# A change to a kernel

A Trainium2 kernel in raw Bass. Each change is traced through the code before it is run; then its result is given, and at the end why.

## The inputs

The reference program's inputs, by name, type and shape:

~~~text
x: float32 [6250, 256]
src: int32 [200000]
dst: int32 [200000]
L0_gnn_Wk: float32 [256, 256]
L0_gnn_bk: float32 [256]
L0_gnn_Wq: float32 [256, 256]
L0_gnn_bq: float32 [256]
L0_gnn_Wv: float32 [256, 256]
L0_gnn_bv: float32 [256]
L0_gnn_Wa: float32 [256, 256]
L0_gnn_ba: float32 [256]
L0_gnn_rel_att: float32 [8, 32, 32]
L0_gnn_rel_msg: float32 [8, 32, 32]
L0_gnn_rel_pri: float32 [8]
L0_gnn_skip: float32 []
L0_mix_kln_weight: float32 [8, 1, 32]
L0_mix_kln_bias: float32 [8, 1, 32]
L0_mix_vln_weight: float32 [8, 1, 32]
L0_mix_vln_bias: float32 [8, 1, 32]
L0_ffn_Wg: float32 [256, 8]
L0_ffn_bg: float32 [8]
L0_ffn_W1: float32 [8, 256, 1024]
L0_ffn_b1: float32 [8, 1024]
L0_ffn_W2: float32 [8, 1024, 256]
L0_ffn_b2: float32 [8, 256]
~~~

## The kernel

This version passes the check below. Parts that the changes do not touch are left out, as marked.

~~~python
from contextlib import ExitStack
import concourse.bass as bass
from concourse import mybir
F32 = mybir.dt.float32
I32 = mybir.dt.int32
U32 = mybir.dt.uint32
ALU = mybir.AluOpType
ACT = mybir.ActivationFunctionType
X = mybir.AxisListType.X
P = 128
N = 6250
E = 200000
D = 256
H = 8
DK = D // H
HALVES = D // P
NT = 50
RT = -(-N // P)
NP = NT * P
SLOTS = 8
GROUPS = 8
FAST = SLOTS * GROUPS
UNROLL = 3
BLOCKS = 13
EROWS = BLOCKS * P
SCHED = 512
SKIP = 65536.0
PASSES = -(-RT * GROUPS // UNROLL)
NEG = -1.0e30
LN_EPS = 1e-5
NE = 8
HID = 1024
HC = HID // P
TOK = 2 * P
PJ = 9
ATT = 30
SPL = 12
FFN = 12
def bcast(ap, dims):
    return ap.to_broadcast(dims)
def build(nc, a, out):
    kvd = nc.dram_tensor("kv_table", (NP, 2 * D), F32, kind="Internal").ap()
    xntd = nc.dram_tensor("xn_transposed", (NT, P, D), F32, kind="Internal").ap()
    aggd = nc.dram_tensor("aggregated", (NT, P, D), F32, kind="Internal").ap()
    rpd = nc.dram_tensor("row_pointers", ((NT + 1) * P, 1), I32, kind="Internal").ap()
    schedd = nc.dram_tensor("schedule", (SCHED, 1), I32, kind="Internal").ap()
    with ExitStack() as root:
        root.enter_context(nc.allow_non_contiguous_dma(reason="columns of a few thousand entries, once"))
        def sb(ctx, name, shape, dt=F32):
            return ctx.enter_context(nc.sbuf_tensor(name, shape, dt))
        def pb(ctx, name, shape, dt=F32):
            return ctx.enter_context(nc.psum_tensor(name, shape, dt))
        def sem(name):
            return root.enter_context(nc.semaphore(name))
        ident = sb(root, "ident", [P, P])
        ones = sb(root, "ones", [P, P])
        a_fold = sb(root, "a_fold", [P, HALVES, D])
        mix_w = sb(root, "mix_w", [P, HALVES, P])
        aba = sb(root, "aba", [P, D])
# ... lines 60 to 77 left out
        bias = sb(pro, "bias", [P, 3 * D])
# ... lines 79 to 175 left out
        w1 = sb(root, "w1", [P, NE, HALVES, HID])
        w2 = sb(root, "w2", [P, NE, HC, D])
        wg = sb(root, "wg", [P, HALVES, NE])
        b1 = sb(root, "b1", [P, NE * HC])
        b1r = sb(root, "b1r", [NE * HC, P])
        b2 = sb(root, "b2", [NE, D])
        bgb = sb(root, "bgb", [P, NE])
        iotae = sb(root, "iotae", [P, NE])
        fx = sb(root, "fx", [P, 2, D])
        fxnt = sb(root, "fxnt", [P, 2, HALVES, P])
        fagg = sb(root, "fagg", [P, 2, D])
        faggt = sb(root, "faggt", [P, 2, HALVES, P])
        x2 = sb(root, "x2", [P, 2, D])
        x3 = sb(root, "x3", [P, 2, D])
        x3t = sb(root, "x3t", [P, HALVES, TOK])
        fst = sb(root, "fst", [P, 2, 6])
        fmv = sb(root, "fmv", [P, 2, 2])
        frs = sb(root, "frs", [P, 2, 1])
        lg = sb(root, "lg", [P, 2, NE])
        top = sb(root, "top", [P, 2, 8])
        topi = sb(root, "topi", [P, 2, 8], U32)
        topf = sb(root, "topf", [P, 2, 8])
        gw = sb(root, "gw", [P, 2, 4])
        wd = sb(root, "wd", [P, 2, NE])
        wd2 = sb(root, "wd2", [P, 2, NE])
        wdt = sb(root, "wdt", [NE, 2, P])
        hid = sb(root, "hid", [P, 2, HC, TOK])
        ffn_ps = ExitStack()
        ps_h = pb(ffn_ps, "ps_h", [P, 4, 2, TOK])
        ps_y = pb(ffn_ps, "ps_y", [P, 2, 2, D])
        ps_a = pb(ffn_ps, "ps_a", [P, 2, D])
        ps_b = pb(ffn_ps, "ps_b", [P, 512])
        names = """pool_const w_in small_in first_in dve_pre dve_prj dve_att dve_pjl dve_attl dve_spt dve_spl dve_ffl ffn_step dve_step act_pre pe_pre
# ... lines 209 to 213 left out
            w_ffn w_ffns fx_in fagg_in fxn_in agt_ps agt_sb res_ps var2 std2 x3_ready x3_ps x3_sb gate_ps gate_d gate_e gate_n wd_ready wdt_ps wdt_sb
            b2_ps h_ps h_sb y_ps y_used out_ready outd in_free b1_ps ffn_const""".split()
        S = {n: sem(n) for n in names}
# ... lines 217 to 220 left out
        def chain(eng, s, i=0, per=0, first=0):
            n = [0]
            def link(ins, carry=False):
                n[0] += 1
                ins.then_inc(s, 1)
                eng.wait_ge(s, i * per + first + n[0])
                if carry:
                    eng.sem_inc(S["dve_step"], 1)
            link.n = n
            return link
# ... lines 231 to 233 left out
        def gather(pool, dst_ap, table, idx_ap, bound, s):
            pool.indirect_dma_start(out=dst_ap, out_offset=None, in_=table,
                                    in_offset=bass.IndirectOffsetOnAxis(ap=idx_ap, axis=0),
                                    bounds_check=bound, oob_is_err=False).then_inc(s, 16)
        def pool_wait(pool, s, value):
            pool.wait_ge(s, value)
            pool.sem_inc(S["pool_step"], 1)
        @block.sync
        def _(sp):
# ... lines 243 to 279 left out
            sp.sem_inc(S["agg_ready"], 1)
            sp.dma_start(wg[:, :, :], a["L0_ffn_Wg"].rearrange("(c p) n -> p c n", p=P)).then_inc(S["w_ffns"], 16)
            sp.dma_start(b1r[:, :], a["L0_ffn_b1"].rearrange("e (c p) -> (e c) p", p=P)).then_inc(S["w_ffns"], 16)
            sp.dma_start(b2[:, :], a["L0_ffn_b2"]).then_inc(S["w_ffns"], 16)
            sp.dma_start(bgb[:, :], a["L0_ffn_bg"].partition_broadcast(P)).then_inc(S["w_ffns"], 16)
            for e in range(NE):
                sp.dma_start(w1[:, e], a["L0_ffn_W1"][e].rearrange("(c p) n -> p c n", p=P)).then_inc(S["w_ffn"], 16)
                sp.dma_start(w2[:, e], a["L0_ffn_W2"][e].rearrange("(c p) n -> p c n", p=P)).then_inc(S["w_ffn"], 16)
            sp.sem_inc(S["x2_free"], 1)
            def load(i):
                sp.dma_start(fagg[:, :, :], aggd[bass.ds(2 * i, 2)].rearrange("t p f -> p t f")).then_inc(S["fx_in"], 16)
                sp.dma_start(fxnt[:, :, :, :], xntd[bass.ds(2 * i, 2)].rearrange("t p (c f) -> p t c f", c=HALVES))\
                    .then_inc(S["fx_in"], 16)
                sp.dma_start(fx[:, :, :], a["x"][bass.ds(2 * i * P, TOK), :].rearrange("(t p) f -> p t f", p=P))\
                    .then_inc(S["fx_in"], 16)
            def store(i):
                sp.wait_ge(S["out_ready"], i + 1)
                sp.dma_start(out[bass.ds(2 * i * P, TOK), :].rearrange("(t p) f -> p t f", p=P), x2[:, :, :])\
                    .then_inc(S["outd"], 16)
                sp.wait_ge(S["outd"], 16 * i + 16)
                sp.sem_inc(S["x2_free"], 1)
            load(0)
            with sp.Fori(0, NT // 2 - 1) as i:
                sp.wait_ge(S["in_free"], i + 1)
                load(i + 1)
                store(i)
            store(NT // 2 - 1)
            sp.wait_ge(S["outd"], 16 * (NT // 2))
        @block.gpsimd
        def _(pool):
            g = nc.gpsimd
            g.memset(ident[:, :], 0.0).then_inc(S["pool_const"], 1)
            g.memset(ones[:, :], 1.0).then_inc(S["pool_const"], 1)
            g.memset(rel[:, :, :, :], 0.0).then_inc(S["pool_const"], 1)
# ... lines 314 to 375 left out
            g.iota(topi[:, 0, :], [[1, NE]], base=0, channel_multiplier=0).then_inc(S["ffn_const"], 1)
        @block.tensor
        def _(pe):
# ... lines 379 to 409 left out
            nc.tensor.transpose(ps_small[0:NT, 0:P], deg_f[:, :], ident[:, :]).then_inc(S["pe_pre"], 1)
# ... lines 411 to 467 left out
            pe.wait_ge(S["agg_ready"], 1)
            pe.wait_ge(S["w_ffns"], 64)
            nc.tensor.transpose(ps_b[:, 0:NE * HC], b1r[:, :], ident[0:NE * HC, 0:NE * HC]).then_inc(S["b1_ps"], 1)
            pe.wait_ge(S["w_ffn"], 16 * 2 * NE)
            pe.wait_ge(S["ffn_const"], 2)
            with pe.Fori(0, NT // 2) as i:
                pe.wait_ge(S["fx_in"], 48 * i + 48)
                pe.wait_ge(S["ffn_step"], i + 1)
                for b in range(2):
                    for c in range(HALVES):
                        ins = nc.tensor.transpose(ps_a[:, b, c * P:(c + 1) * P], fagg[:, b, c * P:(c + 1) * P], ident[:, :])
                ins.then_inc(S["agt_ps"], 1)
                pe.wait_ge(S["agt_sb"], i + 1)
                for b in range(2):
                    for c in range(HALVES):
                        mm(ps_a[:, b, :], faggt[:, b, c, :], a_fold[:, c, :], start=(c == 0), stop=False, skip_group_check=True)
                    for c in range(HALVES):
                        ins = mm(ps_a[:, b, c * P:(c + 1) * P], fxnt[:, b, c, :], mix_w[:, c, :], start=False,
                                 stop=(c == 1), skip_group_check=True)
                ins.then_inc(S["res_ps"], 1)
                pe.wait_ge(S["x3_ready"], i + 1)
                for b in range(2):
                    for c in range(HALVES):
                        ins = nc.tensor.transpose(ps_a[:, c, b * P:(b + 1) * P], x3[:, b, c * P:(c + 1) * P], ident[:, :])
                ins.then_inc(S["x3_ps"], 1)
                pe.wait_ge(S["x3_sb"], i + 1)
                for b in range(2):
                    for c in range(HALVES):
                        ins = mm(ps_b[:, 64 + b * NE:64 + (b + 1) * NE], x3t[:, c, b * P:(b + 1) * P], wg[:, c, :],
                                 start=(c == 0), stop=(c == HALVES - 1), skip_group_check=True)
                ins.then_inc(S["gate_ps"], 1)
                def up(e):
                    for q in range(HC // 2):
                        pe.wait_ge(S["h_sb"], 32 * i + 4 * e + q + 1)
                        for j in range(2):
                            c0 = (2 * q + j) * P
                            for c in range(HALVES):
                                ins = mm(ps_h[:, q, j, :], w1[:, e, c, c0:c0 + P], x3t[:, c, :],
                                         start=(c == 0), stop=(c == HALVES - 1), skip_group_check=True)
                        ins.then_inc(S["h_ps"], 1)
                def down(e):
                    pe.wait_ge(S["h_sb"], 32 * i + 4 * (e + 1) + 4)
                    pe.wait_ge(S["y_used"], 8 * i + e + 1)
                    for b in range(2):
                        for c in range(HC):
                            ins = mm(ps_y[:, e % 2, b, :], hid[:, e % 2, c, b * P:(b + 1) * P], w2[:, e, c, :],
                                     start=(c == 0), stop=(c == HC - 1))
                    ins.then_inc(S["y_ps"], 1)
                up(0)
                for e in range(1, NE):
                    up(e)
                    down(e - 1)
                down(NE - 1)
                pe.wait_ge(S["wd_ready"], i + 1)
                for b in range(2):
                    ins = nc.tensor.transpose(ps_b[0:NE, 128 + b * P:128 + (b + 1) * P], wd[:, b, :], ident[:, :])
                ins.then_inc(S["wdt_ps"], 1)
                pe.wait_ge(S["wdt_sb"], i + 1)
                for b in range(2):
                    ins = mm(ps_a[:, b, :], wdt[:, b, :], b2[:, :], start=True, stop=True)
                ins.then_inc(S["b2_ps"], 1)
        @block.scalar
        def _(act):
# ... lines 531 to 573 left out
            act.wait_ge(S["agg_ready"], 1)
            act.wait_ge(S["b1_ps"], 1)
            ac(b1[:, :], ps_b[:, 0:NE * HC], ACT.Copy).then_inc(S["ffn_const"], 1)
            act.wait_ge(S["ffn_const"], 2)
            act.sem_inc(S["h_sb"], 4)
            with act.Fori(0, NT // 2) as i:
                act.wait_ge(S["agt_ps"], i + 1)
                ac(faggt[:, :, :, :], ps_a[:, :, :].rearrange("p b (c f) -> p b c f", c=HALVES), ACT.Copy).then_inc(S["agt_sb"], 1)
                act.wait_ge(S["var2"], i + 1)
                ac(frs[:, :, :], fmv[:, :, 1:2], ACT.Sqrt, bias=eps_ln).then_inc(S["std2"], 1)
                act.wait_ge(S["x3_ps"], i + 1)
                ac(x3t[:, :, :], ps_a[:, :, :], ACT.Copy).then_inc(S["x3_sb"], 1)
                act.wait_ge(S["gate_d"], i + 1)
                ac(gw[:, :, 1:2], gw[:, :, 0:1], ACT.Exp).then_inc(S["gate_e"], 1)
                for e in range(NE):
                    for q in range(HC // 2):
                        act.wait_ge(S["h_ps"], 32 * i + 4 * e + q + 1)
                        if e > 1:
                            act.wait_ge(S["y_ps"], 8 * i + e - 1)
                        for j in range(2):
                            c = 2 * q + j
                            ins = ac(hid[:, e % 2, c, :], ps_h[:, q, j, :], ACT.Gelu, bias=b1[:, e * HC + c:e * HC + c + 1])
                        ins.then_inc(S["h_sb"], 1)
                act.wait_ge(S["wdt_ps"], i + 1)
                ac(wdt[:, :, :], ps_b[0:NE, 128:128 + 2 * P].rearrange("p (b f) -> p b f", b=2), ACT.Copy).then_inc(S["wdt_sb"], 1)
        @block.vector
        def _(dve):
# ... lines 601 to 625 left out
            v.tensor_copy(a_fold[:, :, :], ps_small[:, :].rearrange("p (c n) -> p c n", c=HALVES)).then_inc(S["dve_pre"], 1)
# ... lines 627 to 754 left out
            def column(tab, t, w):
                return tab[:, bass.ds(t, 1), :].rearrange("p a f -> p (a f)")
            def e3(k):
                return ex[k][:, :].rearrange("p (s h) -> p s h", s=SLOTS)
            def heads(ap):
                return ap.rearrange("p (h d) -> p h d", h=H)
# ... lines 761 to 763 left out
            def scores(k):
                return red(ex[k][:, :], prod[:, :].rearrange("p (a d) -> p a d", d=DK), X, ALU.add)
            def mask(k, neg):
                return tt(e3(k), e3(k), bcast(neg.unsqueeze(2), [P, SLOTS, H]), ALU.add)
            def minus_max(k):
                return red(hneg[k][:, :], e3(k).rearrange("p s h -> p h s"), X, ALU.max, negate=True)
            def running(k, t):
                return tt(nmax[k][:, :], hneg[k][:, :], column(m_tab, t, H), ALU.min)
# ... lines 772 to 791 left out
            def tile_of(place):
                return place // GROUPS
# ... lines 794 to 895 left out
            dve.wait_ge(S["ffn_const"], 2)
            dve.wait_ge(S["w_ffns"], 64)
            link(v.tensor_copy(iotae[:, :], topi[:, 0, :]))
            dve.sem_inc(S["y_used"], 2)
            dve.sem_inc(S["ffn_step"], 1)
            with dve.Fori(0, NT // 2) as i:
                ln = chain(dve, S["dve_ffl"], i, FFN)
                dve.wait_ge(S["res_ps"], i + 1)
                dve.wait_ge(S["fx_in"], 48 * i + 48)
                dve.wait_ge(S["x2_free"], i + 1)
                ln(tt(x2[:, :, :], ps_a[:, :, :], fx[:, :, :], ALU.add))
                dve.sem_inc(S["in_free"], 1)
                ln(tt(x2[:, :, :], x2[:, :, :], bcast(aba[:, :].unsqueeze(1), [P, 2, D]), ALU.add))
                for b in pairs:
                    ins = v.bn_stats(fst[:, b, :], x2[:, b, :])
                ln(ins, carry=True)
                v.bn_aggr(fmv[:, 0, :], fst[:, 0, :])
                v.bn_aggr(fmv[:, 1, :], fst[:, 1, :]).then_inc(S["var2"], 1)
                dve.wait_ge(S["std2"], i + 1)
                ln(v.reciprocal(frs[:, :, :], frs[:, :, :]))
                for b in pairs:
                    ins = ts(x3[:, b, :], x2[:, b, :], fmv[:, b, 0:1], frs[:, b, :], ALU.subtract, ALU.mult)
                ins.then_inc(S["x3_ready"], 1)
                dve.wait_ge(S["gate_ps"], i + 1)
                ln(tt(lg[:, :, :], ps_b[:, 64:64 + 2 * NE].rearrange("p (b e) -> p b e", b=2),
                      bcast(bgb[:, :].unsqueeze(1), [P, 2, NE]), ALU.add), carry=True)
                for b in pairs:
                    ins = v.max(top[:, b, :], lg[:, b, :])
                ln(ins, carry=True)
                for b in pairs:
                    v.max_index(topi[:, b, :], top[:, b, :], lg[:, b, :])
                tt(gw[:, :, 0:1], top[:, :, 1:2], top[:, :, 0:1], ALU.subtract).then_inc(S["gate_d"], 1)
                dve.wait_ge(S["gate_d"], i + 1)
                ln(v.tensor_copy(topf[:, :, :], topi[:, :, :]))
                dve.wait_ge(S["gate_e"], i + 1)
                ln(ts(gw[:, :, 2:3], gw[:, :, 1:2], 1.0, None, ALU.add))
                ln(v.reciprocal(gw[:, :, 3:4], gw[:, :, 2:3]))
                ln(tt(gw[:, :, 2:3], gw[:, :, 1:2], gw[:, :, 3:4], ALU.mult))
                for b in pairs:
                    ts(wd[:, b, :], iotae[:, :], topf[:, b, 0:1], gw[:, b, 3:4], ALU.is_equal, ALU.mult)
                    ins = ts(wd2[:, b, :], iotae[:, :], topf[:, b, 1:2], gw[:, b, 2:3], ALU.is_equal, ALU.mult)
                ln(ins)
                tt(wd[:, :, :], wd[:, :, :], wd2[:, :, :], ALU.add).then_inc(S["wd_ready"], 1)
                dve.wait_ge(S["wd_ready"], i + 1)
                for e in range(NE):
                    dve.wait_ge(S["y_ps"], 8 * i + e + 1)
                    for b in pairs:
                        ins = stt(x2[:, b, :], ps_y[:, e % 2, b, :], wd[:, b, e:e + 1], x2[:, b, :], ALU.mult, ALU.add)
                    ins.then_inc(S["y_used"], 1)
                    dve.wait_ge(S["y_used"], 8 * i + e + 3)
                dve.wait_ge(S["b2_ps"], i + 1)
                ln(tt(x2[:, :, :], x2[:, :, :], ps_a[:, :, :], ALU.add))
                dve.sem_inc(S["out_ready"], 1)
                dve.sem_inc(S["ffn_step"], 1)
                assert ln.n[0] == FFN, ln.n[0]
def kernel(**inputs):
    import numpy as np
    import concourse.bacc as bacc
    from concourse.bass_utils import run_bass_kernel_spmd as run
    nc = bacc.Bacc("TRN2", target_bir_lowering=False, num_devices=1)
    arrays = {k: np.ascontiguousarray(v) for k, v in inputs.items()}
    arrays["x"] = np.concatenate([arrays["x"], np.zeros((NP - N, D), arrays["x"].dtype)])
    arrays["src"] = np.concatenate([arrays["src"], np.zeros(FAST, arrays["src"].dtype)]).reshape(-1, 1)
    arrays["dst"] = np.concatenate([arrays["dst"], np.full(EROWS * P - E, 1 << 20, arrays["dst"].dtype)]).reshape(EROWS, P)
    for k in arrays:
        if "ln_" in k:
            arrays[k] = arrays[k].reshape(-1)
    arrays["L0_gnn_skip"] = arrays["L0_gnn_skip"].reshape(1)
    dram = {k: nc.dram_tensor(k, v.shape, mybir.dt.from_np(v.dtype), kind="ExternalInput").ap() for k, v in arrays.items()}
    out = nc.dram_tensor("out", (NP, D), F32, kind="ExternalOutput").ap()
    build(nc, dram, out)
    r = run(nc, [arrays], core_ids=[0])
    return r.results[0]["out"][:N]
~~~

## The check

Each version is built for the chip and then run in the instruction-level simulator with its race detector on. The run must end, and the outputs must be finite and agree with the reference within bounds. A version can fail by a data race, a semaphore race, a deadlock, NaN or inf, wrong values, a read of memory that it has not written, or a refusal by the build. The simulator fills memory that was never written with NaN and refuses most reads of bytes that still belong to an earlier tile. The race detector takes semaphore waits and drains, with what follows from them, as order. Queue order serves between TensorE's matmuls and transposes, except in the row-tile case below; on another engine it does not order a compute instruction's write after an earlier compute instruction's read, whatever the distance. It also counts as data races, when nothing orders them, two engines on one PSUM bank and 32-partition quadrant, reads included; two matmuls from different row tiles of one tiling mode into one bank and quadrant; and two Pool instructions in which different Q7 cores both read or both write the same 16 partitions, the cores being counted from each operand's start partition. A wait on an engine's compute instruction covers its earlier compute instructions. Most reads of SBUF or PSUM bytes last written under another tensor's name are refused, padding included.

## Change 1, to the kernel above

~~~diff
--- before.py
+++ after.py
@@ -32,10 +32,14 @@
 HID = 1024
 HC = HID // P
 TOK = 2 * P
+NB = 5
+CAP = NP
+TILES = -(-2 * NP // TOK) + NE + 2
+TABLE = 64
 PJ = 9
 ATT = 30
 SPL = 12
-FFN = 12
+RTL = 18
 def bcast(ap, dims):
     return ap.to_broadcast(dims)
 def build(nc, a, out):
@@ -43,6 +47,9 @@
     xntd = nc.dram_tensor("xn_transposed", (NT, P, D), F32, kind="Internal").ap()
     aggd = nc.dram_tensor("aggregated", (NT, P, D), F32, kind="Internal").ap()
     rpd = nc.dram_tensor("row_pointers", ((NT + 1) * P, 1), I32, kind="Internal").ap()
+    x2d = nc.dram_tensor("residual", (NP, D), F32, kind="Internal").ap()
+    xsd = nc.dram_tensor("routed_rows", (NE * CAP + TOK, D), F32, kind="Internal").ap()
+    ysd = nc.dram_tensor("expert_rows", (NE * CAP, D), F32, kind="Internal").ap()
     schedd = nc.dram_tensor("schedule", (SCHED, 1), I32, kind="Internal").ap()
     with ExitStack() as root:
         root.enter_context(nc.allow_non_contiguous_dma(reason="columns of a few thousand entries, once"))
@@ -178,41 +185,71 @@
         wg = sb(root, "wg", [P, HALVES, NE])
         b1 = sb(root, "b1", [P, NE * HC])
         b1r = sb(root, "b1r", [NE * HC, P])
-        b2 = sb(root, "b2", [NE, D])
+        b2b = sb(root, "b2b", [P, NE, D])
         bgb = sb(root, "bgb", [P, NE])
+        iota_i = sb(root, "iota_i", [P, NE], I32)
         iotae = sb(root, "iotae", [P, NE])
-        fx = sb(root, "fx", [P, 2, D])
-        fxnt = sb(root, "fxnt", [P, 2, HALVES, P])
-        fagg = sb(root, "fagg", [P, 2, D])
-        faggt = sb(root, "faggt", [P, 2, HALVES, P])
-        x2 = sb(root, "x2", [P, 2, D])
-        x3 = sb(root, "x3", [P, 2, D])
-        x3t = sb(root, "x3t", [P, HALVES, TOK])
-        fst = sb(root, "fst", [P, 2, 6])
-        fmv = sb(root, "fmv", [P, 2, 2])
-        frs = sb(root, "frs", [P, 2, 1])
-        lg = sb(root, "lg", [P, 2, NE])
-        top = sb(root, "top", [P, 2, 8])
-        topi = sb(root, "topi", [P, 2, 8], U32)
-        topf = sb(root, "topf", [P, 2, 8])
-        gw = sb(root, "gw", [P, 2, 4])
-        wd = sb(root, "wd", [P, 2, NE])
-        wd2 = sb(root, "wd2", [P, 2, NE])
-        wdt = sb(root, "wdt", [NE, 2, P])
-        hid = sb(root, "hid", [P, 2, HC, TOK])
-        ffn_ps = ExitStack()
-        ps_h = pb(ffn_ps, "ps_h", [P, 4, 2, TOK])
-        ps_y = pb(ffn_ps, "ps_y", [P, 2, 2, D])
-        ps_a = pb(ffn_ps, "ps_a", [P, 2, D])
-        ps_b = pb(ffn_ps, "ps_b", [P, 512])
-        names = """pool_const w_in small_in first_in dve_pre dve_prj dve_att dve_pjl dve_attl dve_spt dve_spl dve_ffl ffn_step dve_step act_pre pe_pre
+        region = sb(root, "region", [P, NE])
+        below = sb(root, "below", [P, P])
+        zrows = sb(root, "zrows", [P, 2, D])
+        route_w = sb(root, "route_w", [P, NT, 2])
+        route_r = sb(root, "route_r", [P, NT, 2], I32)
+        base = sb(root, "base", [P, NE])
+        tf = sb(root, "tf", [1, 8, NE])
+        ti = sb(root, "ti", [1, 4, NE], I32)
+        fpos_ei = sb(root, "fpos_ei", [1, TABLE], I32)
+        frow = sb(root, "frow", [1, 3, TABLE])
+        trow = sb(root, "trow", [1, TABLE], I32)
+        rt = ExitStack()
+        fx = sb(rt, "fx", [P, NB, D])
+        fxnt = sb(rt, "fxnt", [P, NB, HALVES, P])
+        fagg = sb(rt, "fagg", [P, NB, D])
+        faggt = sb(rt, "faggt", [P, NB, HALVES, P])
+        x2 = sb(rt, "x2", [P, NB, D])
+        x3 = sb(rt, "x3", [P, NB, D])
+        x3t = sb(rt, "x3t", [P, NB, HALVES, P])
+        fst = sb(rt, "fst", [P, NB, 6])
+        fmv = sb(rt, "fmv", [P, NB, 2])
+        frs = sb(rt, "frs", [P, NB, 1])
+        lg = sb(rt, "lg", [P, NB, NE])
+        top = sb(rt, "top", [P, NB, 8])
+        topi = sb(rt, "topi", [P, NB, 8], U32)
+        topf = sb(rt, "topf", [P, NB, 8])
+        gw = sb(rt, "gw", [P, NB, 4])
+        pick = sb(rt, "pick", [P, 2, NB, NE])
+        both = sb(rt, "both", [P, NB, NE])
+        posn = sb(rt, "posn", [P, NB, NE])
+        prow = sb(rt, "prow", [P, 2, NB, NE])
+        rowf = sb(rt, "rowf", [P, 2, NB])
+        rowi = sb(rt, "rowi", [P, 2, NB], I32)
+        rt_ps = ExitStack()
+        ps_r = pb(rt_ps, "ps_r", [P, NB + 1, D])
+        ps_t2 = pb(rt_ps, "ps_t2", [P, NB + 1, D])
+        ps_b = pb(rt_ps, "ps_b", [P, 512])
+        rt_ps.close()
+        rt.close()
+        xp = ExitStack()
+        xs = sb(xp, "xs", [P, 2, D])
+        xst = sb(xp, "xst", [P, HALVES, TOK])
+        hid = sb(xp, "hid", [P, HC, TOK])
+        yst = sb(xp, "yst", [P, 2, D])
+        xp_ps = ExitStack()
+        ps_h = pb(xp_ps, "ps_h", [P, 4, 2, TOK])
+        ps_y = pb(xp_ps, "ps_y", [P, 2, 512])
+        ps_x = pb(xp_ps, "ps_x", [P, 2, D])
+        xp_ps.close()
+        xp.close()
+        cidx = [sb(root, f"cidx{b}", [P, 2], I32) for b in range(2)]
+        cy = [sb(root, f"cy{b}", [P, 2, D]) for b in range(2)]
+        cx = [sb(root, f"cx{b}", [P, D]) for b in range(2)]
+        names = """pool_const w_in small_in first_in dve_pre dve_prj dve_att dve_pjl dve_attl dve_spt dve_spl dve_rtl dve_cbl c_free0 c_free1 cx_in0 cx_in1 cy_in0 cy_in1 cr0 cr1 out0 out1 dve_step act_pre pe_pre
             block_ready rows_in start_ready start_out end_in window_in sched_ready sched_out sched_in prep_done
             tables_ready pool_step pool_ready
             xnt_ready kvst_ready st_free xnt_out kv_out x2_free x_in0 x_in1 x_free var_ready std_ready xn_ready xt_ps hss_ready hstd_ready
             nh_ready proj_ps gram_ps x_loaded prj_stored gram_done mix_ready
             va_ready vb_ready half_summed summed o_idx o_winin o_kvidx o_gath o_sready o_pready o_vready o_sum att_done agg_out agg_ready left
-            w_ffn w_ffns fx_in fagg_in fxn_in agt_ps agt_sb res_ps var2 std2 x3_ready x3_ps x3_sb gate_ps gate_d gate_e gate_n wd_ready wdt_ps wdt_sb
-            b2_ps h_ps h_sb y_ps y_used out_ready outd in_free b1_ps ffn_const""".split()
+            w_ffn w_ffns fx_in in_free agt_ps agt_sb res_ps var2 std2 x3_ready x3_ps x3_sb gate_ps gate_d gate_e both_ready rank_ps rows_ready scattered x2_ready x2_out route_done scat_free
+            tab_ready dve_tab zero_out xs_in xs_free xs_ps xs_sb h_ps h_sb hid_done y_ps y_used y_ready y_out y_free experts_done cx_in cidx_ready cy_in out_ready outd b1_ps b1_sb ffn_const""".split()
         S = {n: sem(n) for n in names}
         idx_ready = [sem(f"idx_ready{k}") for k in range(UNROLL)]
         gathered = [sem(f"gathered{k}") for k in range(UNROLL)]
@@ -280,31 +317,60 @@
             sp.sem_inc(S["agg_ready"], 1)
             sp.dma_start(wg[:, :, :], a["L0_ffn_Wg"].rearrange("(c p) n -> p c n", p=P)).then_inc(S["w_ffns"], 16)
             sp.dma_start(b1r[:, :], a["L0_ffn_b1"].rearrange("e (c p) -> (e c) p", p=P)).then_inc(S["w_ffns"], 16)
-            sp.dma_start(b2[:, :], a["L0_ffn_b2"]).then_inc(S["w_ffns"], 16)
             sp.dma_start(bgb[:, :], a["L0_ffn_bg"].partition_broadcast(P)).then_inc(S["w_ffns"], 16)
+            sp.dma_start(b2b[:, :, :], a["L0_ffn_b2"].partition_broadcast(P)).then_inc(S["w_ffns"], 16)
+            def load(i):
+                sp.dma_start(fagg[:, :, :], aggd[bass.ds(NB * i, NB)].rearrange("t p f -> p t f")).then_inc(S["fx_in"], 16)
+                sp.dma_start(fxnt[:, :, :, :], xntd[bass.ds(NB * i, NB)].rearrange("t p (c f) -> p t c f", c=HALVES))\
+                    .then_inc(S["fx_in"], 16)
+                sp.dma_start(fx[:, :, :], a["x"][bass.ds(NB * P * i, NB * P), :].rearrange("(t p) f -> p t f", p=P))\
+                    .then_inc(S["fx_in"], 16)
+            def store(i):
+                sp.wait_ge(S["x2_ready"], i + 1)
+                sp.dma_start(x2d[bass.ds(NB * P * i, NB * P), :].rearrange("(t p) f -> p t f", p=P), x2[:, :, :])\
+                    .then_inc(S["x2_out"], 16)
+                sp.wait_ge(S["x2_out"], 16 * i + 16)
+                sp.sem_inc(S["x2_free"], 1)
+            sp.sem_inc(S["x2_free"], 1)
+            load(0)
             for e in range(NE):
                 sp.dma_start(w1[:, e], a["L0_ffn_W1"][e].rearrange("(c p) n -> p c n", p=P)).then_inc(S["w_ffn"], 16)
                 sp.dma_start(w2[:, e], a["L0_ffn_W2"][e].rearrange("(c p) n -> p c n", p=P)).then_inc(S["w_ffn"], 16)
-            sp.sem_inc(S["x2_free"], 1)
-            def load(i):
-                sp.dma_start(fagg[:, :, :], aggd[bass.ds(2 * i, 2)].rearrange("t p f -> p t f")).then_inc(S["fx_in"], 16)
-                sp.dma_start(fxnt[:, :, :, :], xntd[bass.ds(2 * i, 2)].rearrange("t p (c f) -> p t c f", c=HALVES))\
-                    .then_inc(S["fx_in"], 16)
-                sp.dma_start(fx[:, :, :], a["x"][bass.ds(2 * i * P, TOK), :].rearrange("(t p) f -> p t f", p=P))\
-                    .then_inc(S["fx_in"], 16)
-            def store(i):
-                sp.wait_ge(S["out_ready"], i + 1)
-                sp.dma_start(out[bass.ds(2 * i * P, TOK), :].rearrange("(t p) f -> p t f", p=P), x2[:, :, :])\
-                    .then_inc(S["outd"], 16)
-                sp.wait_ge(S["outd"], 16 * i + 16)
-                sp.sem_inc(S["x2_free"], 1)
-            load(0)
-            with sp.Fori(0, NT // 2 - 1) as i:
+            with sp.Fori(0, NT // NB - 1) as i:
                 sp.wait_ge(S["in_free"], i + 1)
                 load(i + 1)
                 store(i)
-            store(NT // 2 - 1)
-            sp.wait_ge(S["outd"], 16 * (NT // 2))
+            store(NT // NB - 1)
+            sp.wait_ge(S["tab_ready"], 1)
+            for e in range(NE):
+                row = sp.value_load(ti[0:1, 2, e:e + 1], min_val=0, max_val=NE * CAP)
+                sp.dma_start(xsd[bass.ds(row, TOK), :].rearrange("(b p) f -> p b f", p=P), zrows[:, :, :])\
+                    .then_inc(S["zero_out"], 16)
+            sp.wait_ge(S["zero_out"], 16 * NE)
+            sp.wait_ge(S["route_done"], 3)
+            def tile_row(f):
+                return sp.value_load(trow[0:1, bass.ds(f, 1)], min_val=0, max_val=NE * CAP - TOK)
+            def load_rows(f):
+                sp.wait_ge(S["xs_free"], f + 1)
+                sp.dma_start(xs[:, :, :], xsd[bass.ds(tile_row(f), TOK), :].rearrange("(b p) f -> p b f", p=P))\
+                    .then_inc(S["xs_in"], 16)
+            tiles = sp.value_load(ti[0:1, 3, 0:1], min_val=NE, max_val=TABLE - 1)
+            sp.sem_inc(S["y_free"], 1)
+            load_rows(0)
+            with sp.Fori(0, tiles) as f:
+                load_rows(f + 1)
+                sp.wait_ge(S["y_ready"], f + 1)
+                sp.dma_start(ysd[bass.ds(tile_row(f), TOK), :].rearrange("(b p) f -> p b f", p=P), yst[:, :, :])\
+                    .then_inc(S["y_out"], 16)
+                sp.wait_ge(S["y_out"], 16 * f + 16)
+                sp.sem_inc(S["y_free"], 1)
+            sp.sem_inc(S["experts_done"], 1)
+            with sp.Fori(0, NT // 2) as i:
+                for b in range(2):
+                    sp.wait_ge(S[f"c_free{b}"], i + 1)
+                    sp.dma_start(cx[b][:, :], x2d[bass.ds((2 * i + b) * P, P), :]).then_inc(S[f"cx_in{b}"], 16)
+            sp.wait_ge(S["out0"], 16 * (NT // 2))
+            sp.wait_ge(S["out1"], 16 * (NT // 2))
         @block.gpsimd
         def _(pool):
             g = nc.gpsimd
@@ -373,7 +439,30 @@
                             gather(pool, kv[0][:, s, :], kvd, idx[0][:, s:s + 1], N - 1, S["o_gath"])
             pool.sem_inc(S["left"], 1)
             pool.wait_ge(S["agg_ready"], 1)
-            g.iota(topi[:, 0, :], [[1, NE]], base=0, channel_multiplier=0).then_inc(S["ffn_const"], 1)
+            g.iota(iota_i[:, :], [[1, NE]], base=0, channel_multiplier=0).then_inc(S["ffn_const"], 1)
+            g.iota(fpos_ei[:, :], [[1, TABLE]], base=0, channel_multiplier=0).then_inc(S["ffn_const"], 1)
+            g.memset(zrows[:, :, :], 0.0).then_inc(S["ffn_const"], 1)
+            g.memset(below[:, :], 1.0).then_inc(S["ffn_const"], 1)
+            pool.wait_ge(S["ffn_const"], 4)
+            g.affine_select(out=below[:, :], in_=below[:, :], compare_op=ALU.is_ge, fill=0.0, base=-1,
+                            pattern=[[1, P]], channel_multiplier=-1).then_inc(S["ffn_const"], 1)
+            pool.sem_inc(S["scat_free"], 1)
+            with pool.Fori(0, NT // NB) as i:
+                pool_wait(pool, S["rows_ready"], i + 1)
+                for b in range(NB):
+                    for j in range(2):
+                        pool.indirect_dma_start(out=xsd, out_offset=bass.IndirectOffsetOnAxis(ap=rowi[:, j, b:b + 1], axis=0),
+                                                in_=x3[:, b, :], in_offset=None, bounds_check=NE * CAP - 1,
+                                                oob_is_err=False).then_inc(S["scattered"], 16)
+                pool_wait(pool, S["scattered"], 32 * NB * i + 32 * NB)
+                pool.sem_inc(S["scat_free"], 1)
+            pool.sem_inc(S["route_done"], 1)
+            pool.wait_ge(S["experts_done"], 1)
+            with pool.Fori(0, NT // 2) as i:
+                for b in range(2):
+                    pool_wait(pool, S["cidx_ready"], 2 * i + b + 1)
+                    for j in range(2):
+                        gather(pool, cy[b][:, j, :], ysd, cidx[b][:, j:j + 1], NE * CAP - 1, S[f"cy_in{b}"])
         @block.tensor
         def _(pe):
             mm = nc.tensor.matmul
@@ -468,64 +557,70 @@
             pe.wait_ge(S["agg_ready"], 1)
             pe.wait_ge(S["w_ffns"], 64)
             nc.tensor.transpose(ps_b[:, 0:NE * HC], b1r[:, :], ident[0:NE * HC, 0:NE * HC]).then_inc(S["b1_ps"], 1)
-            pe.wait_ge(S["w_ffn"], 16 * 2 * NE)
-            pe.wait_ge(S["ffn_const"], 2)
-            with pe.Fori(0, NT // 2) as i:
+            pe.wait_ge(S["ffn_const"], 5)
+            pe.wait_ge(S["b1_sb"], 1)
+            with pe.Fori(0, NT // NB) as i:
                 pe.wait_ge(S["fx_in"], 48 * i + 48)
-                pe.wait_ge(S["ffn_step"], i + 1)
-                for b in range(2):
+                for b in range(NB):
                     for c in range(HALVES):
-                        ins = nc.tensor.transpose(ps_a[:, b, c * P:(c + 1) * P], fagg[:, b, c * P:(c + 1) * P], ident[:, :])
+                        ins = nc.tensor.transpose(ps_t2[:, b, c * P:(c + 1) * P], fagg[:, b, c * P:(c + 1) * P], ident[:, :])
                 ins.then_inc(S["agt_ps"], 1)
                 pe.wait_ge(S["agt_sb"], i + 1)
-                for b in range(2):
+                for b in range(NB):
                     for c in range(HALVES):
-                        mm(ps_a[:, b, :], faggt[:, b, c, :], a_fold[:, c, :], start=(c == 0), stop=False, skip_group_check=True)
+                        mm(ps_r[:, b, :], faggt[:, b, c, :], a_fold[:, c, :], start=(c == 0), stop=False, skip_group_check=True)
                     for c in range(HALVES):
-                        ins = mm(ps_a[:, b, c * P:(c + 1) * P], fxnt[:, b, c, :], mix_w[:, c, :], start=False,
+                        ins = mm(ps_r[:, b, c * P:(c + 1) * P], fxnt[:, b, c, :], mix_w[:, c, :], start=False,
                                  stop=(c == 1), skip_group_check=True)
                 ins.then_inc(S["res_ps"], 1)
                 pe.wait_ge(S["x3_ready"], i + 1)
-                for b in range(2):
+                for b in range(NB):
                     for c in range(HALVES):
-                        ins = nc.tensor.transpose(ps_a[:, c, b * P:(b + 1) * P], x3[:, b, c * P:(c + 1) * P], ident[:, :])
+                        ins = nc.tensor.transpose(ps_t2[:, b, c * P:(c + 1) * P], x3[:, b, c * P:(c + 1) * P], ident[:, :])
                 ins.then_inc(S["x3_ps"], 1)
                 pe.wait_ge(S["x3_sb"], i + 1)
-                for b in range(2):
+                for b in range(NB):
                     for c in range(HALVES):
-                        ins = mm(ps_b[:, 64 + b * NE:64 + (b + 1) * NE], x3t[:, c, b * P:(b + 1) * P], wg[:, c, :],
+                        ins = mm(ps_b[:, b * NE:(b + 1) * NE], x3t[:, b, c, :], wg[:, c, :],
                                  start=(c == 0), stop=(c == HALVES - 1), skip_group_check=True)
                 ins.then_inc(S["gate_ps"], 1)
-                def up(e):
+                pe.wait_ge(S["both_ready"], i + 1)
+                sel = both[:, :, :].rearrange("p b e -> p (b e)")
+                mm(ps_b[:, 64:64 + NB * NE], below[:, :], sel, start=True, stop=True)
+                mm(ps_b[:, 128:128 + NB * NE], ones[:, :], sel, start=True, stop=True).then_inc(S["rank_ps"], 1)
+            pe.sem_inc(S["route_done"], 1)
+            pe.wait_ge(S["tab_ready"], 1)
+            pe.wait_ge(S["w_ffn"], 16 * 2 * NE)
+            pe.sem_inc(S["xs_free"], 1)
+            def turn(f):
+                pe.wait_ge(S["xs_in"], 16 * f + 16)
+                for b in range(2):
+                    for c in range(HALVES):
+                        ins = nc.tensor.transpose(ps_x[:, c, b * P:(b + 1) * P], xs[:, b, c * P:(c + 1) * P], ident[:, :])
+                ins.then_inc(S["xs_ps"], 1)
+            turn(0)
+            for e in range(NE):
+                n = pe.value_load(ti[0:1, 0, e:e + 1], min_val=1, max_val=CAP // TOK)
+                n0 = pe.value_load(ti[0:1, 1, e:e + 1], min_val=0, max_val=TABLE - 1)
+                with pe.Fori(0, n) as i:
+                    f = n0 + i
+                    pe.wait_ge(S["xs_sb"], f + 1)
                     for q in range(HC // 2):
-                        pe.wait_ge(S["h_sb"], 32 * i + 4 * e + q + 1)
+                        pe.wait_ge(S["h_sb"], 4 * f + q + 1)
                         for j in range(2):
                             c0 = (2 * q + j) * P
                             for c in range(HALVES):
-                                ins = mm(ps_h[:, q, j, :], w1[:, e, c, c0:c0 + P], x3t[:, c, :],
+                                ins = mm(ps_h[:, q, j, :], w1[:, e, c, c0:c0 + P], xst[:, c, :],
                                          start=(c == 0), stop=(c == HALVES - 1), skip_group_check=True)
                         ins.then_inc(S["h_ps"], 1)
-                def down(e):
-                    pe.wait_ge(S["h_sb"], 32 * i + 4 * (e + 1) + 4)
-                    pe.wait_ge(S["y_used"], 8 * i + e + 1)
+                    turn(f + 1)
+                    pe.wait_ge(S["h_sb"], 4 * f + 8)
                     for b in range(2):
+                        pe.wait_ge(S["y_used"], 2 * f + b + 1)
                         for c in range(HC):
-                            ins = mm(ps_y[:, e % 2, b, :], hid[:, e % 2, c, b * P:(b + 1) * P], w2[:, e, c, :],
+                            ins = mm(ps_y[:, b, 0:D], hid[:, c, b * P:(b + 1) * P], w2[:, e, c, :],
                                      start=(c == 0), stop=(c == HC - 1))
-                    ins.then_inc(S["y_ps"], 1)
-                up(0)
-                for e in range(1, NE):
-                    up(e)
-                    down(e - 1)
-                down(NE - 1)
-                pe.wait_ge(S["wd_ready"], i + 1)
-                for b in range(2):
-                    ins = nc.tensor.transpose(ps_b[0:NE, 128 + b * P:128 + (b + 1) * P], wd[:, b, :], ident[:, :])
-                ins.then_inc(S["wdt_ps"], 1)
-                pe.wait_ge(S["wdt_sb"], i + 1)
-                for b in range(2):
-                    ins = mm(ps_a[:, b, :], wdt[:, b, :], b2[:, :], start=True, stop=True)
-                ins.then_inc(S["b2_ps"], 1)
+                        ins.then_inc(S["y_ps"], 1)
         @block.scalar
         def _(act):
             ac = nc.scalar.activation
@@ -573,29 +668,46 @@
             act.sem_inc(S["left"], 1)
             act.wait_ge(S["agg_ready"], 1)
             act.wait_ge(S["b1_ps"], 1)
-            ac(b1[:, :], ps_b[:, 0:NE * HC], ACT.Copy).then_inc(S["ffn_const"], 1)
-            act.wait_ge(S["ffn_const"], 2)
-            act.sem_inc(S["h_sb"], 4)
-            with act.Fori(0, NT // 2) as i:
+            ac(b1[:, :], ps_b[:, 0:NE * HC], ACT.Copy).then_inc(S["b1_sb"], 1)
+            with act.Fori(0, NT // NB) as i:
                 act.wait_ge(S["agt_ps"], i + 1)
-                ac(faggt[:, :, :, :], ps_a[:, :, :].rearrange("p b (c f) -> p b c f", c=HALVES), ACT.Copy).then_inc(S["agt_sb"], 1)
+                ac(faggt[:, :, :, :], ps_t2[:, 0:NB, :].rearrange("p b (c f) -> p b c f", c=HALVES), ACT.Copy)\
+                    .then_inc(S["agt_sb"], 1)
                 act.wait_ge(S["var2"], i + 1)
                 ac(frs[:, :, :], fmv[:, :, 1:2], ACT.Sqrt, bias=eps_ln).then_inc(S["std2"], 1)
                 act.wait_ge(S["x3_ps"], i + 1)
-                ac(x3t[:, :, :], ps_a[:, :, :], ACT.Copy).then_inc(S["x3_sb"], 1)
+                ac(x3t[:, :, :, :], ps_t2[:, 0:NB, :].rearrange("p b (c f) -> p b c f", c=HALVES), ACT.Copy)\
+                    .then_inc(S["x3_sb"], 1)
                 act.wait_ge(S["gate_d"], i + 1)
                 ac(gw[:, :, 1:2], gw[:, :, 0:1], ACT.Exp).then_inc(S["gate_e"], 1)
-                for e in range(NE):
+            act.wait_ge(S["tab_ready"], 1)
+            act.wait_ge(S["route_done"], 3)
+            act.sem_inc(S["h_sb"], 4)
+            def turned(f):
+                act.wait_ge(S["xs_ps"], f + 1)
+                ac(xst[:, :, :], ps_x[:, :, :], ACT.Copy).then_inc(S["xs_sb"], 1)
+            turned(0)
+            act.sem_inc(S["xs_free"], 1)
+            for e in range(NE):
+                n = act.value_load(ti[0:1, 0, e:e + 1], min_val=1, max_val=CAP // TOK)
+                n0 = act.value_load(ti[0:1, 1, e:e + 1], min_val=0, max_val=TABLE - 1)
+                with act.Fori(0, n) as i:
+                    f = n0 + i
                     for q in range(HC // 2):
-                        act.wait_ge(S["h_ps"], 32 * i + 4 * e + q + 1)
-                        if e > 1:
-                            act.wait_ge(S["y_ps"], 8 * i + e - 1)
+                        act.wait_ge(S["h_ps"], 4 * f + q + 1)
                         for j in range(2):
                             c = 2 * q + j
-                            ins = ac(hid[:, e % 2, c, :], ps_h[:, q, j, :], ACT.Gelu, bias=b1[:, e * HC + c:e * HC + c + 1])
+                            ins = ac(hid[:, c, :], ps_h[:, q, j, :], ACT.Gelu, bias=b1[:, e * HC + c:e * HC + c + 1])
                         ins.then_inc(S["h_sb"], 1)
-                act.wait_ge(S["wdt_ps"], i + 1)
-                ac(wdt[:, :, :], ps_b[0:NE, 128:128 + 2 * P].rearrange("p (b f) -> p b f", b=2), ACT.Copy).then_inc(S["wdt_sb"], 1)
+                    turned(f + 1)
+                    act.sem_inc(S["xs_free"], 1)
+            with act.Fori(0, NT // 2) as i:
+                for b in range(2):
+                    act.wait_ge(S[f"cr{b}"], i + 1)
+                    act.dma_start(out[bass.ds((2 * i + b) * P, P), :], cx[b][:, :]).then_inc(S[f"out{b}"], 16)
+                for b in range(2):
+                    act.wait_ge(S[f"out{b}"], 16 * i + 16)
+                    act.sem_inc(S[f"c_free{b}"], 1)
         @block.vector
         def _(dve):
             v = nc.vector
@@ -893,61 +1005,128 @@
             link(tt(acc4, acc4, bcast(z_tab[:, :, :].rearrange("p t h -> p (t h)").unsqueeze(2), [P, NT * H, DK]), ALU.mult))
             dve.sem_inc(S["att_done"], 1)
             dve.wait_ge(S["agg_ready"], 1)
-            dve.wait_ge(S["ffn_const"], 2)
+            dve.wait_ge(S["ffn_const"], 5)
             dve.wait_ge(S["w_ffns"], 64)
-            link(v.tensor_copy(iotae[:, :], topi[:, 0, :]))
-            dve.sem_inc(S["y_used"], 2)
-            dve.sem_inc(S["ffn_step"], 1)
-            with dve.Fori(0, NT // 2) as i:
-                ln = chain(dve, S["dve_ffl"], i, FFN)
+            link(v.tensor_copy(iotae[:, :], iota_i[:, :]))
+            link(ts(region[:, :], iotae[:, :], float(CAP), None, ALU.mult))
+            link(v.memset(base[:, :], 0.0))
+            tiles_b = range(NB)
+            with dve.Fori(0, NT // NB) as i:
+                ln = chain(dve, S["dve_rtl"], i, RTL)
                 dve.wait_ge(S["res_ps"], i + 1)
                 dve.wait_ge(S["fx_in"], 48 * i + 48)
                 dve.wait_ge(S["x2_free"], i + 1)
-                ln(tt(x2[:, :, :], ps_a[:, :, :], fx[:, :, :], ALU.add))
+                ln(tt(x2[:, :, :], ps_r[:, 0:NB, :], fx[:, :, :], ALU.add))
                 dve.sem_inc(S["in_free"], 1)
-                ln(tt(x2[:, :, :], x2[:, :, :], bcast(aba[:, :].unsqueeze(1), [P, 2, D]), ALU.add))
-                for b in pairs:
+                ln(tt(x2[:, :, :], x2[:, :, :], bcast(aba[:, :].unsqueeze(1), [P, NB, D]), ALU.add))
+                dve.sem_inc(S["x2_ready"], 1)
+                for b in tiles_b:
                     ins = v.bn_stats(fst[:, b, :], x2[:, b, :])
                 ln(ins, carry=True)
-                v.bn_aggr(fmv[:, 0, :], fst[:, 0, :])
-                v.bn_aggr(fmv[:, 1, :], fst[:, 1, :]).then_inc(S["var2"], 1)
+                for b in tiles_b:
+                    ins = v.bn_aggr(fmv[:, b, :], fst[:, b, :])
+                ins.then_inc(S["var2"], 1)
                 dve.wait_ge(S["std2"], i + 1)
                 ln(v.reciprocal(frs[:, :, :], frs[:, :, :]))
-                for b in pairs:
+                dve.wait_ge(S["scat_free"], i + 1)
+                for b in tiles_b:
                     ins = ts(x3[:, b, :], x2[:, b, :], fmv[:, b, 0:1], frs[:, b, :], ALU.subtract, ALU.mult)
                 ins.then_inc(S["x3_ready"], 1)
                 dve.wait_ge(S["gate_ps"], i + 1)
-                ln(tt(lg[:, :, :], ps_b[:, 64:64 + 2 * NE].rearrange("p (b e) -> p b e", b=2),
-                      bcast(bgb[:, :].unsqueeze(1), [P, 2, NE]), ALU.add), carry=True)
-                for b in pairs:
+                ln(tt(lg[:, :, :], ps_b[:, 0:NB * NE].rearrange("p (b e) -> p b e", b=NB),
+                      bcast(bgb[:, :].unsqueeze(1), [P, NB, NE]), ALU.add), carry=True)
+                for b in tiles_b:
                     ins = v.max(top[:, b, :], lg[:, b, :])
                 ln(ins, carry=True)
-                for b in pairs:
-                    v.max_index(topi[:, b, :], top[:, b, :], lg[:, b, :])
+                for b in tiles_b:
+                    ins = v.max_index(topi[:, b, :], top[:, b, :], lg[:, b, :])
                 tt(gw[:, :, 0:1], top[:, :, 1:2], top[:, :, 0:1], ALU.subtract).then_inc(S["gate_d"], 1)
                 dve.wait_ge(S["gate_d"], i + 1)
                 ln(v.tensor_copy(topf[:, :, :], topi[:, :, :]))
+                for j in range(2):
+                    ins = tt(pick[:, j], bcast(iotae[:, :].unsqueeze(1), [P, NB, NE]),
+                             bcast(topf[:, :, j:j + 1], [P, NB, NE]), ALU.is_equal)
+                ln(ins)
+                tt(both[:, :, :], pick[:, 0], pick[:, 1], ALU.add).then_inc(S["both_ready"], 1)
                 dve.wait_ge(S["gate_e"], i + 1)
                 ln(ts(gw[:, :, 2:3], gw[:, :, 1:2], 1.0, None, ALU.add))
                 ln(v.reciprocal(gw[:, :, 3:4], gw[:, :, 2:3]))
-                ln(tt(gw[:, :, 2:3], gw[:, :, 1:2], gw[:, :, 3:4], ALU.mult))
+                v.tensor_copy(route_w[:, bass.ds(NB * i, NB), 0:1], gw[:, :, 3:4])
+                tt(route_w[:, bass.ds(NB * i, NB), 1:2], gw[:, :, 1:2], gw[:, :, 3:4], ALU.mult)
+                dve.wait_ge(S["rank_ps"], i + 1)
+                for b in tiles_b:
+                    tt(posn[:, b, :], ps_b[:, 64 + b * NE:64 + (b + 1) * NE], base[:, :], ALU.add)
+                    ln(tt(base[:, :], ps_b[:, 128 + b * NE:128 + (b + 1) * NE], base[:, :], ALU.add))
+                ln(tt(posn[:, :, :], posn[:, :, :], bcast(region[:, :].unsqueeze(1), [P, NB, NE]), ALU.add))
+                for j in range(2):
+                    ins = tt(prow[:, j], pick[:, j], posn[:, :, :], ALU.mult)
+                ln(ins)
+                ln(red(rowf[:, :, :], prow[:, :, :, :], X, ALU.add))
+                v.tensor_copy(route_r[:, bass.ds(NB * i, NB), :].rearrange("p t j -> p j t"), rowf[:, :, :])
+                v.tensor_copy(rowi[:, :, :], rowf[:, :, :]).then_inc(S["rows_ready"], 1)
+                assert ln.n[0] == RTL, ln.n[0]
+            cnt, tn, tend, gain, zr = (tf[0:1, j, :] for j in range(5))
+            dve.wait_ge(S["rows_ready"], NT // NB)
+            link(ts(cnt, base[0:1, :], float(TOK - 1), None, ALU.add))
+            link(v.tensor_copy(ti[0:1, 0, :], cnt))
+            link(ts(ti[0:1, 1, :], ti[0:1, 0, :], TOK.bit_length() - 1, None, ALU.logical_shift_right))
+            link(v.tensor_copy(tn, ti[0:1, 1, :]))
+            link(ts(tn, tn, 1.0, None, ALU.max))
+            link(v.tensor_tensor_scan(tend, ones[0:1, 0:NE], tn, 0.0, ALU.mult, ALU.add))
+            link(ts(gain, tn, -float(TOK), float(CAP), ALU.mult, ALU.add))
+            link(tt(zr, region[0:1, :], base[0:1, :], ALU.add))
+            v.tensor_copy(ti[0:1, 0, :], tn)
+            v.tensor_copy(ti[0:1, 2, :], zr)
+            v.tensor_copy(ti[0:1, 3, 0:1], tend[:, NE - 1:NE])
+            link(tt(ti[0:1, 1, :], tend, tn, ALU.subtract))
+            pos_f, row_f, add_f = (frow[0:1, j, :] for j in range(3))
+            link(v.tensor_copy(pos_f, fpos_ei[:, :]))
+            link(ts(row_f, pos_f, float(TOK), None, ALU.mult))
+            for e in range(NE - 1):
+                link(ts(add_f, pos_f, tend[:, e:e + 1], gain[:, e:e + 1], ALU.is_ge, ALU.mult))
+                link(tt(row_f, row_f, add_f, ALU.add))
+            link(ts(add_f, pos_f, tend[:, NE - 1:NE], None, ALU.is_lt))
+            link(tt(row_f, row_f, add_f, ALU.mult))
+            link(v.tensor_copy(trow[:, :], row_f))
+            dve.sem_inc(S["route_done"], 1)
+            dve.sem_inc(S["tab_ready"], 1)
+            dve.sem_inc(S["y_used"], 2)
+            dve.wait_ge(S["route_done"], 3)
+            for e in range(NE):
+                n = dve.value_load(ti[0:1, 0, e:e + 1], min_val=1, max_val=CAP // TOK)
+                n0 = dve.value_load(ti[0:1, 1, e:e + 1], min_val=0, max_val=TABLE - 1)
+                with dve.Fori(0, n) as i:
+                    f = n0 + i
+                    dve.wait_ge(S["y_free"], f + 1)
+                    for b in pairs:
+                        dve.wait_ge(S["y_ps"], 2 * f + b + 1)
+                        tt(yst[:, b, :], ps_y[:, b, 0:D], b2b[:, e, :], ALU.add).then_inc(S["y_used"], 1)
+                    dve.wait_ge(S["y_used"], 2 * f + 4)
+                    dve.sem_inc(S["y_ready"], 1)
+            dve.wait_ge(S["experts_done"], 1)
+            dve.sem_inc(S["c_free0"], 1)
+            dve.sem_inc(S["c_free1"], 1)
+            def combine(b, i):
+                dve.wait_ge(S[f"cy_in{b}"], 32 * i + 32)
+                dve.wait_ge(S[f"cx_in{b}"], 16 * i + 16)
+                for j in range(2):
+                    w = route_w[:, bass.ds(2 * i + b, 1), j:j + 1].rearrange("p a j -> p (a j)")
+                    stt(cx[b][:, :], cy[b][:, j, :], w, cx[b][:, :], ALU.mult, ALU.add)\
+                        .then_inc(S["dve_cbl" if j == 0 else f"cr{b}"], 1)
+                    if j == 0:
+                        dve.wait_ge(S["dve_cbl"], 2 * i + b + 1)
+                dve.wait_ge(S[f"cr{b}"], i + 1)
+            def next_rows(b, t):
+                v.tensor_copy(cidx[b][:, :], route_r[:, bass.ds(t, 1), :].rearrange("p a j -> p (a j)"))\
+                    .then_inc(S["cidx_ready"], 1)
+            next_rows(0, 0)
+            next_rows(1, 1)
+            with dve.Fori(0, NT // 2 - 1) as i:
                 for b in pairs:
-                    ts(wd[:, b, :], iotae[:, :], topf[:, b, 0:1], gw[:, b, 3:4], ALU.is_equal, ALU.mult)
-                    ins = ts(wd2[:, b, :], iotae[:, :], topf[:, b, 1:2], gw[:, b, 2:3], ALU.is_equal, ALU.mult)
-                ln(ins)
-                tt(wd[:, :, :], wd[:, :, :], wd2[:, :, :], ALU.add).then_inc(S["wd_ready"], 1)
-                dve.wait_ge(S["wd_ready"], i + 1)
-                for e in range(NE):
-                    dve.wait_ge(S["y_ps"], 8 * i + e + 1)
-                    for b in pairs:
-                        ins = stt(x2[:, b, :], ps_y[:, e % 2, b, :], wd[:, b, e:e + 1], x2[:, b, :], ALU.mult, ALU.add)
-                    ins.then_inc(S["y_used"], 1)
-                    dve.wait_ge(S["y_used"], 8 * i + e + 3)
-                dve.wait_ge(S["b2_ps"], i + 1)
-                ln(tt(x2[:, :, :], x2[:, :, :], ps_a[:, :, :], ALU.add))
-                dve.sem_inc(S["out_ready"], 1)
-                dve.sem_inc(S["ffn_step"], 1)
-                assert ln.n[0] == FFN, ln.n[0]
+                    combine(b, i)
+                    next_rows(b, 2 * i + 2 + b)
+            for b in pairs:
+                combine(b, NT // 2 - 1)
 def kernel(**inputs):
     import numpy as np
     import concourse.bacc as bacc
~~~

### Trace

1. The hunks in order.
 - Constants: NB=5, CAP=6400, TABLE=64, RTL=18.
 - DRAM: x2d, xsd and ysd added.
 - Tensors: rt group (fx..rowi), xp group (xs, xst, hid, yst), then cidx/cy/cx on root; PSUM ps_r, ps_t2, ps_b, then ps_h, ps_y, ps_x.
 - Names: many semaphores replaced.
 - SP: load/store by 5 tiles, zero rows, tile loads, expert stores, cx loads.
 - Pool: constants, scatters, gathers.
 - PE: routing by 5 tiles, then per-expert loops.
 - ACT: the same split, plus output DMAs.
 - DVE: routing, tables, expert bias, combine.

2. PSUM sizes. ps_r and ps_t2 are 6 x 256 x 4 = 6 KiB, 3 banks each; ps_b is 1; the sum is 7. After `rt_ps.close()`, ps_h takes 8 KiB (4 banks), ps_y 2, ps_x 1, again 7 of 8. Each ps_r[:, b] is half a bank. For one b, `start` is set on the first a_fold matmul, and b+1's start in the same bank clears bits only after b's group has ended. The last one of b has `stop` set before b+1 begins, so no partial sum is lost.

3. Counts of small semaphores. w_ffns: wg, b1r, bgb, b2b give 64, matching `wait_ge(S["w_ffns"], 64)`. ffn_const: four Pool instructions, wait 4, then affine_select makes 5. route_done: Pool, PE, DVE one each, all waits at 3. scattered: 5 x 2 x 16 = 160 = 32*NB. No wait can be met by a different subset.

4. RTL. ln calls: x2, aba, bn_stats, reciprocal (4); lg, max, topf, pick (8); gw2, reciprocal (10); base five times (15); posn, prow, rowf (18). The assert holds.

5. Routing trips between engines. i=0: PE transposes fagg to ps_t2, ACT copies to faggt, PE fills ps_r, DVE reads it, x3 goes back. i=1: PE overwrites ps_t2 after its own wait on x3_sb 1; ps_r after agt_sb, with DVE's ps_r read of i=0 before x3_ready 1, which PE waited for. Does the gate matmul of i=1 hit ps_b while DVE reads ranks of i=0? PE waits x3_sb 2, which follows x3_ready 2, later than the rank reads in DVE's chain. x3 and rowi are rewritten only after `dve.wait_ge(S["scat_free"], i + 1)`, so the scatters' reads are closed.

6. DVE's same-engine hazards in the rank loop. The lines are
 `tt(posn[:, b, :], ps_b[:, 64 + ...], base[:, :], ALU.add)`
 `ln(tt(base[:, :], ps_b[:, 128 + ...], base[:, :], ALU.add))`.
 For b=0 the first reads base, and the second, with no wait between, writes base. The semaphore of the second is waited for only after it, so posn of b=1 reads the new base safely. But does anything order the write after posn's read of b=0? The posn instruction has no increment and no wait follows it before the base write. The check says that queue order on an engine other than TensorE does not order a write after an earlier read. The Trainium skill, on VectorE, says the pipeline drain between instructions is a start gap and not a fence on data; it demonstrates that for reads after writes, so here the check's own rule decides. Nothing separates these two accesses, in any of the 5 trips of b and 10 of i.

7. Comparison with neighbours. In the same loop the other reuse cases have a wait: gw, frs, fst, top and rowf are each rewritten after a linked instruction or a cross-engine wait. `both` is rewritten after rank_ps. The tables after the loop use `link` on every read-then-write of cnt, ti, row_f and add_f. The base pair is the lone exception in the routing code.

8. Tables. tn = ceil(count/256) with minimum 1; tend its running sum; trow at index f >= tiles is 0, legal for the extra load. Zero rows start at region + base and run 256 rows; counts are far below 6400 on balanced data, and xsd has TOK extra rows. Scatters may land beside the zero DMAs at distinct rows. Both are waited for before load_rows(0): zero_out by SP, scatters through route_done.

9. Expert loop, f=0: PE's xs_free makes 1, load_rows(0), turn(0), ACT turned(0) sets xst and xs_free 2. ACT's increment follows PE's through xs_in and xs_ps, so the wait for 1 has one meaning. Up waits h_sb 1..4 (initial 4), turn(1) waits xs_in 32, down waits h_sb 8 and y_used 1, 2. DVE waits y_ps 1, 2 and y_free 1; SP stores after y_ready 1. f=1 uses h_sb 5..8 and 12. Last f=tiles-1: load_rows(tiles) waits xs_free tiles+1, which turned(tiles-1) supplies. No cycle.

10. Reuse of SBUF after xp.close(). xs is 2 KiB, xst 2 KiB, hid 8 KiB, yst 2 KiB. cidx0, cidx1, cy0, cy1, cx0, cx1 follow from the same top if the stack frees as it appears to, so cy1 (after a few bytes and 2 KiB) covers most of xst. Is ACT's final `turned(tiles)`, which writes xst, ordered before the gather into cy1? The gather follows cidx_ready, experts_done, y_out, y_ready, y_ps, and PE's last down. That down waits h_sb 4*tiles+4, given by Gelu before turned(tiles) on ACT. PE waits no xs_sb tiles+1, and SP never waits for xs_free tiles+2. So this write is also unordered against the gather, given that layout. xs itself is safe, since turn(tiles) precedes the last down on PE.

11. Combine. cidx[b] is rewritten after cy_in and cr of the previous tile; cx is reloaded after out{b}; stt is waited through dve_cbl. Counts 32*i+32 match two gathers. Nothing fails here.

12. Weighing. The base pair is met first, in the first routing trip, and no wait stands between read and write on any schedule. The xst/cy overlap comes later and rests on allocation. SBUF total cannot be formed from the printed lines, and a build refusal is not shown. The forecast is a data race report on base.

Verdict before the run: it fails with a data race (chance of passing: 7 in 100).

### Result

The version failed with a data race.

~~~text
RaceCondition: Single-core race (core 0)
WRITE(cy0) without proper synchronization with prior op WRITE(xst) which is Activation instruction #3802, but this WRITE is only synchronized with Activation instructions through #3801. The current op is SDMA packets on SWDGE queue 0 (qPoolDynamic) engines 0,1,2,3,4,5,6,7,8,9,10,11,12,13,14,15 (#2797 on engine 0).
Prior Instruction I-2917 : ACT Activation wait:S[xs_ps]>=R[Activation_tmp_2914] out=[dt.float32@xst_set:[[512, 128], [1, 512]]] in=[dt.float32@ps_x_set:[[512, 128], [1, 512]], 0, 1, 0] func=ActivationFunctionType.Copy  update:S[xs_sb]++1
Current Instruction I-1093 :  PL DMACopy out=[dt.float32@cy0_set+256:[[512, 128], [1, 256]]] in=[dt.float32@expert_rows_set:[[256, 51200], [1, 256]], dt.int32@cidx0_set+1:[[2, 128], [1, 1]], R[Pool_val_51199_1091]] queue=qPoolDynamic mode=Copy oob_is_err=False cce_op=AluOpType.bypass single_packet=False ant_dge_precooked=False  update:S[cy_in0]+=16
~~~

## Trying a fix

Step 10 found it: Activation #3802 (I-2917) is `turned(tiles)`, copying `ps_x` to `xst`; #3801, the last Gelu, is as far as the gather I-1093 is ordered. The message shows `cy0`, second half, where that step named `cy1`. SP must wait for that copy's `xs_sb` before `experts_done`.

~~~diff
--- before.py
+++ after.py
@@ -365,4 +365,5 @@
                 sp.wait_ge(S["y_out"], 16 * f + 16)
                 sp.sem_inc(S["y_free"], 1)
+            sp.wait_ge(S["xs_sb"], tiles + 1)
             sp.sem_inc(S["experts_done"], 1)
             with sp.Fori(0, NT // 2) as i:
~~~

`turned(0)` and one copy per tile give `xs_sb` exactly tiles + 1 increments, so the wait ends and covers #3802. `experts_done` then carries that order to Pool and DVE, and SP's own `cx` loads follow it. ACT needs nothing from SP after `load_rows(tiles)`, so no cycle appears. No space is added. The remaining risks are the `base` pair of step 6, which this run passed without a report, and a combine fault hidden so far. Chance of passing: 88 in 100.

The patched version passed the check.

The patched version passed, not run on a chip: the last copy is now ordered before `experts_done`, which cures the fault. The pass does not prove the `base` pair sound. Given up is only the overlap of that unused copy with the combine's start. "SP must wait" is too strong: `cidx`, `cy` and `cx` allocated before `rt = ExitStack()` would share no bytes with `xst`, given room. "ACT needs nothing from SP" holds only up to the copy in `turned(tiles)`: ACT's later waits on `cr0` and `cr1` depend, through DVE, on `experts_done` and on SP's `cx` loads. The new wait needs only that copy, which comes before them on ACT, so there is still no cycle. No other printed place shows the slip.

## Why change 1 failed

The check's rule decides: a wait on an engine's compute instruction covers its earlier compute instructions, never a later one. The waits for the Gelus therefore leave out the copy that follows them on ACT. Before the change `x3t` and `hid` were allocated on `root`, with no group closed over them and nothing allocated there afterwards, so a late copy could meet no new owner.

On a chip a late Copy would overwrite gathered rows. Nothing forbids it, but the gather also waits on a store, for which the Trainium skill, on DMA, gives a fixed cost of about 2 µs, so harm is unclear (not run).

The trace in hindsight. The outcome was foreseen with the wrong cause ranked first. Step 10 held the reported cause, and its counts recompute. It named `cy1`, which under its layout does cover most of `xst`, but left out that the end of `cy0` reaches `xst` too.

Step 12 ranked `base` first and forecast a report on it. Its accesses do come earlier, yet the failing run reported a later pair, and the patched version passed with the `base` lines untouched. Why step 6's read-then-write escaped report is not printed, and the simulator settles nothing there about a chip.

Step 8 rested on a guess, "balanced data". Recomputed counts in steps 2, 3, 4 and 9 hold.

To carry over. When tensors are allocated over a closed group's bytes, follow the last reads and the last writes of that group's bytes by every engine and DMA, including a prefetch trip whose result nobody uses, to a wait that reaches the first new write.
